# A change to a kernel

A Trainium2 kernel in raw Bass. Each change is traced through the code before it is run; then its result is given, and at the end why.

## The inputs

From the reference program:

~~~python
kernel_name = 'mk_flamingo_gated_d2_seqx_r8_3fe86b'
~~~

The reference program's inputs, by name, type and shape:

~~~text
x: float32 [16, 128, 256]
ctx_2048: float32 [16, 128, 256]
itok_BxS_0_1023: int32 [16, 128]
g_xattn: float32 [2]
g_ffn: float32 [2]
L0_xattn_ssm_kernel: float32 [16, 256]
L0_xattn_D: float32 [16]
L0_ffn_Wr: float32 [16, 256]
L0_ffn_bias: float32 [16]
L0_ffn_Wg: float32 [16, 256, 128]
L0_ffn_Wu: float32 [16, 256, 128]
L0_ffn_Wd: float32 [16, 128, 256]
L0_ffn_sWg: float32 [256, 128]
L0_ffn_sWu: float32 [256, 128]
L0_ffn_sWd: float32 [128, 256]
L1_xattn_W_kvc: float32 [256, 64]
L1_xattn_W_dq: float32 [256, 96]
L1_xattn_W_uq: float32 [96, 2048]
L1_xattn_W_qr: float32 [96, 1024]
L1_xattn_W_uk: float32 [64, 2048]
L1_xattn_W_kr: float32 [64, 64]
L1_xattn_W_uv: float32 [64, 2048]
L1_xattn_W_o: float32 [2048, 256]
L1_ffn_w1: float32 [682, 256]
L1_ffn_w3: float32 [682, 256]
L1_ffn_w2: float32 [256, 682]
~~~

## The kernel

This version passes the check below. Parts that the changes do not touch are left out, as marked.

~~~python
import concourse.bass as bass
from concourse import mybir
from contextlib import ExitStack
B, S, D = 16, 128, 256
NT = 16
DK = D // 128
E, I = 16, 128
NH0, HD0 = 16, 8
NB = 47
H, HD, KVC, QC, R = 16, 128, 64, 96, 64
HID = 682
NC = (HID + 127) // 128
# ... lines 13 to 17 left out
NEG = -1e30
LOOKBACK = 8
# ... lines 20 to 23 left out
C_ID, C_COS, C_SIN, C_K4 = 0, 128, 256, 384
C_TRI, C_THR, C_IOTA, C_BLK, C_UP = 512, 768, 784, 800, 800 + NB
C_J = C_UP + 128
C_B = C_J + HD0
C_P = C_B + B
NCF = C_P + 1
def flamingo_kernel(nc, x, ctxd, segT, gates, ssm, ssmD, WrT, rbias, Wg, Wu, Wd, sWg, sWu, sWd,
# ... lines 31 to 38 left out
    with ctx:
        def sb(name, shape, dt=f32):
            return ctx.enter_context(nc.sbuf_tensor(name, shape, dt))
        def sem(name):
            return ctx.enter_context(nc.semaphore(name))
        cf = sb("cf", [128, NCF])
        cb = sb("cb", [128, 256], bf16)
        ident, cosT, sinT = cf[:, C_ID:C_ID + 128], cf[:, C_COS:C_COS + 128], cf[:, C_SIN:C_SIN + 128]
        identb, trib = cb[:, 0:128], cb[:, 128:256]
        onesb = sb("onesb", [128, 128], bf16)
        onesf = sb("onesf", [128, 128])
        X = sb("X", [128, NT, D])
        XN = sb("XN", [128, NT, D])
        CT = sb("CT", [128, DK, NT, 128])
        QT = sb("QT", [128, DK, NT, 128])
# ... lines 54 to 58 left out
        Wr = sb("Wr", [128, DK, E])
# ... lines 60 to 64 left out
        R2 = sb("R2", [128, 1536])
        CW = sb("CW", [128, H // 2, D])
# ... lines 67 to 75 left out
        zk = sb("zk", [NH0, 384])
        dsb = sb("dsb", [NH0, 1])
        small = sb("small", [128, 64])
        small2 = sb("small2", [128, 128])
        wc = sb("wc", [128, 2, NT])
# ... lines 81 to 83 left out
        eid = sb("eid", [128, NB], i32)
        segi = sb("segi", [128, B], i32)
        segf = sb("segf", [128, B])
        AR = sb("AR", [128, 15872])
        def ar(lo, n):
            return AR[:, lo:lo + n]
        T = ar(0, 4096).rearrange("p (h l) -> p h l", h=NH0)
        kv = ar(8192, 2 * DK * NPAIR * B).rearrange("p (u k n) -> p u k n", u=2, k=DK)
        o = 8192 + 2 * DK * NPAIR * B
        prod = ar(o, 2 * DK * 64 * B).rearrange("p (u k n) -> p u k n", u=2, k=DK)
        K01 = ar(0, 2048).rearrange("p (b s) -> p b s", b=B)
        K10 = ar(2048, 2048).rearrange("p (b s) -> p b s", b=B)
        KVr = ar(4096, 1024).rearrange("p (b c) -> p b c", b=B)
        maskb = ar(5120, 1024).bitcast(bf16).rearrange("p (b k) -> p b k", b=B)
        RT = ar(6144, 2048)
        SG = 8192
        uqT = ar(SG, H * QC).rearrange("p (h c) -> p h c", h=H)
        ukT = ar(SG + 1536, H * KVC).rearrange("p (h c) -> p h c", h=H)
        uvT = ar(SG + 2560, H * KVC).rearrange("p (h c) -> p h c", h=H)
        wo = ar(SG + 3584, H * D).rearrange("p (h d) -> p h d", h=H)
        XNf = XN[:, :, :].rearrange("p t d -> p (t d)")
# ... lines 105 to 107 left out
        hh = XNf[:, 1792:2048].rearrange("p (u d) -> p u d", u=2)
        hT = XNf[:, 2048:2304].rearrange("p (u d) -> p u d", u=2)
        yb = XNf[:, 2304:3328].rearrange("p (u d) -> p u d", u=4)
# ... lines 111 to 119 stand in the diff
        Q = WE[:, 0:2048].rearrange("p (u h n) -> p u h n", u=2, h=2)
        P = WE[:, 2048:4096].rearrange("p (u i k) -> p u i k", u=2, i=8)
        PT = WE[:, 4096:6144].rearrange("p (u i k) -> p u i k", u=2, i=8)
        ra = WE[:, 6144:7168].rearrange("p (u n) -> p u n", u=2)
        rbm = WE[:, 7168:8192].rearrange("p (u n) -> p u n", u=2)
        CTf = CT[:, :, :, :].rearrange("p k t n -> p (k t n)")
        QTf = QT[:, :, :, :].rearrange("p k t n -> p (k t n)")
# ... lines 127 to 130 left out
        w1f = ar(SG, DK * HID).rearrange("p (k n) -> p k n", k=DK)
        w3f = ar(SG + DK * HID, DK * HID).rearrange("p (k n) -> p k n", k=DK)
        w2f = ar(SG + 2 * DK * HID, NC * D).rearrange("p (c d) -> p c d", c=NC)
        o = SG + 2 * DK * HID + NC * D
        w1q = ar(o, HID).bitcast(bf16).rearrange("p (k n) -> p k n", k=DK)
        w3q = ar(o + HID, HID).bitcast(bf16).rearrange("p (k n) -> p k n", k=DK)
        w2q = ar(o + 2 * HID, NC * D // 2).bitcast(bf16).rearrange("p (c d) -> p c d", c=NC)
# ... lines 138 to 146 left out
        wtmp = RT[:, 0:1536]
        rs = R2[:, 0:16].rearrange("p (u i) -> p u i", u=2)
        nm = R2[:, 16:32].rearrange("p (u i) -> p u i", u=2)
        mx = R2[:, 32:48].rearrange("p (u i) -> p u i", u=2)
        ri = R2[:, 48:64].rearrange("p (u i) -> p u i", u=2)
        PSt = ctx.enter_context(nc.psum_tensor("PS", [128, 8, 512], f32))
        def bank(k, n=1):
            return PSt[:, k, :] if n == 1 else PSt[:, k:k + n, :]
        Xn = nc.dram_tensor("Xn", [NT * 128, D], f32, kind="Internal").ap()
        YG = nc.dram_tensor("YG", [NB * 128, D], f32, kind="Internal").ap()
        Z = nc.dram_tensor("Z", [NH0, 384], f32, kind="Internal").ap()
# ... lines 158 to 167 left out
        s.x2 = sem("x2")
        s.x3 = sem("x3")
        s.yg0 = sem("yg0")
# ... lines 171 to 179 stand in the diff
        s.seg = sem("seg")
        s.xn2 = sem("xn2")
        s.xn_out = sem("xn_out")
        s.out_ready = sem("out_ready")
        s.sh_res = sem("sh_res")
# ... lines 185 to 187 left out
        s.qr_w = sem("qr_w")
        s.res2 = sem("res2")
        s.w_ffn = sem("w_ffn")
# ... lines 191 to 198 stand in the diff
        s.x_xp = sem("x_xp")
# ... lines 200 to 207 stand in the diff
        s.sh_silu = sem("sh_silu")
        s.xg_xp = sem("xg_xp")
        s.gu_ready = sem("gu_ready")
# ... lines 211 to 242 left out
        s.dn_ready = sem("dn_ready")
        s.g_hi = sem("g_hi")
        s.kv_ready = sem("kv_ready")
# ... lines 246 to 260 stand in the diff
        s.slots = sem("slots")
        s.slotsB = sem("slotsB")
        s.h_T = sem("h_T")
# ... lines 264 to 276 left out
        s.mask = sem("mask")
        s.kr_sb = sem("kr_sb")
        s.scale_sb = sem("scale_sb")
        s.scale_r = sem("scale_r")
        s.ternary = sem("ternary")
# ... lines 282 to 287 stand in the diff
        s.d_stats = sem("d_stats")
        s.rstd4 = sem("rstd4")
        s.rope_mul = sem("rope_mul")
# ... lines 291 to 298 stand in the diff
        ctx_in = [s.ctx0, s.ctx1, s.ctx2, s.ctx3]
        x_in = [s.x0, s.x1, s.x2, s.x3]
        yg_out = [s.yg0, s.yg1, s.yg2, s.yg3]
        block = ctx.enter_context(nc.Block())
        @block.sync
# ... lines 304 to 320 stand in the diff
                             (sWgu[:, :, 1, :], sWu.rearrange("(k p) c -> p k c", p=128)),
                             (sWdn[:, :], sWd)):
                sp.dma_start(dst, src).then_inc(s.shared_w, 16)
            for k in range(DK):
                for c, w in ((0, Wg), (1, Wu)):
                    sp.dma_start(WGU[:, k, :, c * I:(c + 1) * I],
                                 w.rearrange("e (k p) c -> k p e c", p=128)[k]).then_inc(s.moe_w, 16)
            sp.dma_start(WD, Wd.rearrange("e p d -> p e d")).then_inc(s.moe_w, 16)
            for a in range(2):
                sp.dma_start(Wk2[:, :, a, :], Wkvc.rearrange("(k p) c -> p k c", p=128)).then_inc(s.ab_w, 16)
                sp.dma_start(Wkr2[:, a, :], Wkr).then_inc(s.ab_w, 16)
            sp.dma_start(Wdqs[:, :, :], Wdq.rearrange("(k p) c -> p k c", p=128)).then_inc(s.ab_w, 16)
            sp.dma_start(segi[:, :], segT).then_inc(s.seg, 16)
            for t in range(NT):
                sp.wait_ge(s.xn2, t + 1)
                sp.dma_start(Xn[t * 128:(t + 1) * 128, :], XN[:, t, :]).then_inc(s.xn_out, 16)
            sp.wait_ge(s.out_ready, NT)
            for dst, src in ((uqT, WuqT), (ukT, WukT), (uvT, WuvT), (wo, Wo)):
                sp.dma_start(dst, src.rearrange("(h p) c -> p h c", p=128)).then_inc(s.ab_w, 16)
            for c in range(4):
                sp.wait_ge(s.sh_res, c + 1)
                for j in range(HD0):
                    dst = Xm.rearrange("b (h j) d -> j b h d", j=HD0)[j]
                    sp.dma_start(dst[:, 4 * c:4 * c + 4, :], X[j * B:(j + 1) * B, 4 * c:4 * c + 4, :]).then_inc(s.xm_out, 16)
            sp.wait_ge(s.xm_out, 4 * HD0 * 16)
            sp.dma_start(X[:, :, :], Xm.rearrange("b s d -> s b d")).then_inc(s.xin, 16)
            sp.wait_ge(s.y_blk, NB)
            sp.dma_start(WRA, Wqr).then_inc(s.qr_w, 16)
            sp.wait_ge(s.res2, B)
            sp.dma_start(w1f, w1T.rearrange("(k p) n -> p k n", p=128)).then_inc(s.w_ffn, 16)
            sp.dma_start(w3f, w3T.rearrange("(k p) n -> p k n", p=128)).then_inc(s.w_ffn, 16)
            sp.wait_ge(s.w_abs, 1)
            sp.dma_start(w2f[:, 0:NC - 1, :], w2T[0:(NC - 1) * 128, :].rearrange("(c p) d -> p c d", p=128)).then_inc(s.w_ffn, 16)
            sp.dma_start(w2f[0:HID - (NC - 1) * 128, NC - 1, :], w2T[(NC - 1) * 128:HID, :]).then_inc(s.w_ffn, 16)
            for b in range(B):
                sp.wait_ge(s.yout, b + 1)
                sp.dma_start(out[b], X[:, b, :]).then_inc(s.out_dma, 16)
# ... lines 358 to 368 stand in the diff
                                     scale=rstd[:, t:t + 1]).then_inc(signal, 1)
            for c in range(5):
                if c < 4:
# ... lines 372 to 374 left out
                if c >= 1:
                    for u in (2 * c - 2, 2 * c - 1):
                        act.wait_ge(s.x_xp, u + 1)
                        nc.scalar.activation(QT[:, :, 2 * u:2 * u + 2, :].rearrange("p k t n -> p t k n"),
                                             bank(6 + u % 2).rearrange("p (t k n) -> p t k n", t=2, k=DK), ACT.Copy).then_inc(s.x_T, 1)
            act.wait_ge(s.small, 16)
            nc.scalar.activation(tg[:, :], gt[:, :], ACT.Tanh).then_inc(s.tg_ready, 1)
# ... lines 382 to 391 stand in the diff
            for g in range(4):
                act.wait_ge(s.sh_up, g + 1)
                nc.scalar.activation(shs[:, g, :], bank(2 * (g % 2)), ACT.Silu).then_inc(s.sh_silu, 1)
            for n in range(NB + 4):
                if n < NB:
# ... lines 397 to 399 left out
                    nc.scalar.activation(xgT[:, n % 2, :, :], bank(n % 2)[:, 0:256].rearrange("p (k t) -> p k t", k=DK),
                                         ACT.Copy).then_inc(s.xg_T, 1)
                m = n - 1
                if 0 <= m < NB:
# ... lines 404 to 411 left out
            def latent(g, c):
                if c < 2:
                    act.wait_ge(s.xn3_xp, 2 * g + c + 1)
                    nc.scalar.activation(xbT[:, :, c * 256:(c + 1) * 256], bank(4).rearrange("p (k n) -> p k n", k=DK),
                                         ACT.Copy).then_inc(s.xn3_T, 1)
                else:
                    act.wait_ge(s.qc_ready, g + 1)
                    nc.scalar.activation(qc[g % 2], bank(4)[0:QC, :], ACT.Copy).then_inc(s.qc_sb, 1)
            def q_nope(u):
# ... lines 421 to 423 left out
                nc.scalar.activation(Q[0:64, u % 2, 0, :], bank(2)[0:64, :], ACT.Copy)
                nc.scalar.activation(Q[64:128, u % 2, 1, :], bank(2)[64:128, :], ACT.Copy).then_inc(s.q_n, 1)
# ... lines 426 to 434 left out
            for c in range(2):
                act.wait_ge(s.ab_ready, c + 1)
                nc.scalar.activation(WN[:, 4 * c:4 * c + 4, :, :], bank(4 + c)[0:QC, :].rearrange("p (m a c) -> p m a c", a=2, c=KVC),
                                     ACT.Copy).then_inc(s.ab_sb, 1)
            for c in range(4):
                act.wait_ge(s.cw_ready, c + 1)
                nc.scalar.activation(CW[:, 2 * c:2 * c + 2, :], bank(6 + c % 2).rearrange("p (m d) -> p m d", m=2),
                                     ACT.Copy).then_inc(s.cw_sb, 1)
            for c in range(2):
                act.wait_ge(s.kt_ready, c + 1)
                nc.scalar.activation(KVr[:, 8 * c:8 * c + 8, :], bank(6 + c).rearrange("p (b c) -> p b c", b=8), ACT.Copy).then_inc(s.kt_sb, 1)
            def split_rows(g, t):
# ... lines 447 to 449 left out
                nc.scalar.activation(xp[g % 2][0][:, :, t * 256:(t + 1) * 256],
                                     bank(t if g else 4).rearrange("p (k n) -> p k n", k=DK), ACT.Copy).then_inc(s.split_hi, 1)
# ... lines 452 to 455 left out
            for u in range(33):
                g, m = u // 8, u % 8
                if u >= 1:
# ... lines 459 to 461 left out
                    nc.scalar.activation(PT[:, (u - 1) % 2, 0:4, :], bank(5).rearrange("p (i q) -> p i q", i=4), ACT.Copy).then_inc(s.pt_a, 1)
# ... lines 463 to 472 left out
                if u >= 1:
# ... lines 474 to 476 left out
                    nc.scalar.activation(OT[(u - 1) // 8 % 2][:, (u - 1) % 8, :, :], bank(7).rearrange("p (b q) -> p b q", b=4),
                                         ACT.Copy).then_inc(s.ot_ready, 1)
# ... lines 479 to 488 left out
            for n in range(4 * NC):
# ... lines 490 to 499 left out
                nc.scalar.activation(gs[g % 2][0][0:m, c, :], gg[0:m, n % 2, :], ACT.Copy).then_inc(s.g_hi, 1)
                if c in (1, 2) and g < 3:
                    split_rows(g + 1, c - 1)
        @block.tensor
# ... lines 504 to 510 stand in the diff
                    pe.wait_ge(s.x_T, u - 1)
                for t in range(2):
                    for k in range(DK):
                        ins = tr(bank(6 + u % 2)[:, (2 * t + k) * 128:(2 * t + k + 1) * 128],
                                 XN[:, 2 * u + t, k * 128:(k + 1) * 128], ident)
                ins.then_inc(s.x_xp, 1)
            def conv(h):
                pe.wait_ge(s.kv_ready, h + 1)
                if h % 4 == 0:
                    pe.wait_ge(toep[h // 4], 16)
                if h >= 2:
                    pe.wait_ge(s.prod_raw, h - 1)
                p = 3 * (h % 2)
                for lo, dst, n0, n in ((0, bank(p)[:, 0:PA * B], 0, PA * B), (0, bank(p + 2)[:, 0:PB * B], PA * B, PB * B),
                                       (1, bank(p + 1)[:, 0:PA * B], 0, PA * B),
                                       (1, bank(p + 2)[:, PB * B:2 * PB * B], PA * B, PB * B)):
                    for k in range(lo + 1):
                        ins = mm(dst, T[:, h, (lo - k) * 128:(lo - k + 1) * 128], kv[:, h % 2, k, n0:n0 + n],
                                 start=(k == 0), stop=(k == lo))
                ins.then_inc(s.y_ready, 1)
            def token_sum(t):
                pe.wait_ge(s.prod_ready, t + 1)
# ... lines 533 to 573 stand in the diff
                    for k in range(DK):
# ... lines 575 to 601 stand in the diff
                ins = mm(bank(6)[:, v * B:(v + 1) * B], SP4[:, v, :], cf[:, C_B:C_B + B], start=True, stop=True)
            ins.then_inc(s.spread_ps, 1)
# ... lines 604 to 606 left out
            pe.wait_ge(s.sh_res, 4)
            experts = {}
            for n in range(NB + 3):
                if n < NB:
# ... lines 611 to 613 left out
                    for k in range(DK):
                        ins = tr(bank(n % 2)[:, k * 128:(k + 1) * 128], xg[:, n % 4, k * 128:(k + 1) * 128], ident)
                    ins.then_inc(s.xg_xp, 1)
                m = n - 1
                if 0 <= m < NB:
                    e = pe.value_load(eid[0:1, m:m + 1], min_val=0, max_val=E - 1)
# ... lines 620 to 623 left out
                    for k in range(DK):
                        ins = mm(bank(2 + m % 2)[:, 0:2 * I], xgT[:, m % 2, k, :], WGU[:, k, bass.ds(e, 1), :].rearrange("p e c -> p (e c)"),
# ... lines 626 to 628 left out
                if 0 <= m < NB:
# ... lines 630 to 632 left out
                    tr(bank(4 + m % 2)[:, 0:I], hh[:, m % 2, :], ident).then_inc(s.h_xp, 1)
# ... lines 634 to 661 left out
            def project(u):
# ... lines 663 to 667 left out
                mm(bank(2), WN[:, m, :, :].rearrange("p a c -> p (a c)"), qc[g % 2], start=True, stop=True).then_inc(s.proj_n, 1)
                if u:
                    pe.wait_ge(s.rope_read, u)
                mm(bank(3), WRA[:, m, :, :].rearrange("p a c -> p (a c)"), qc[g % 2], start=True, stop=True).then_inc(s.proj, 1)
# ... lines 672 to 709 left out
            pe.wait_ge(s.y_sb, NB)
# ... lines 711 to 723 left out
            for c in range(4):
                if c >= 2:
                    pe.wait_ge(s.cw_sb, c - 1)
                for i in range(4):
                    h = 4 * c + i
                    lo = 64 * (h % 2)
# ... lines 730 to 777 left out
            pe.wait_ge(s.mask, 2)
# ... lines 779 to 783 left out
            for u in range(33):
# ... lines 785 to 811 left out
                if u == FFN_SCALE:
                    pe.wait_ge(s.abs_sum, 3)
                    pe.wait_ge(s.res3, u - 8)
                    mm(bank(4)[:, 0:3], onesf[:, :], small[:, 32:35], start=True, stop=True).then_inc(s.scale_r, 1)
# ... lines 816 to 844 left out
        def _(pool):
# ... lines 846 to 851 left out
            def rsqrt(lo, n, wait, value, signal, shifted=False):
                pool.wait_ge(wait, value)
                nc.gpsimd.tensor_scalar(rstd[:, lo:lo + n], mv[:, lo:lo + n, 1], LN_EPS, None, ALU.add).then_inc(s.pool, 1)
                done[0] += 1
                pool.wait_ge(s.pool, done[0])
                ins = tt(rstd[:, lo:lo + n], rstd[:, lo:lo + n], mhalf[:, lo:lo + n], ALU.pow)
                if not shifted:
                    ins.then_inc(signal, 1)
                    return
                ins.then_inc(s.pool, 1)
                nc.gpsimd.tensor_scalar(shift[:, lo:lo + n], mv[:, lo:lo + n, 0], -1.0, None, ALU.mult).then_inc(s.pool, 1)
                done[0] += 2
                pool.wait_ge(s.pool, done[0])
                tt(shift[:, lo:lo + n], shift[:, lo:lo + n], rstd[:, lo:lo + n], ALU.mult).then_inc(signal, n)
            def products(h):
                pool.wait_ge(ctx_in[h // 4], 16)
                if h >= 2:
                    pool.wait_ge(s.y_ready, h - 1)
                for i in range(HD0):
                    n = i + 1
                    c = CT[:, :, h, :]
                    ins = tt(kv[:, h % 2, :, pair(i) * B:(pair(i) + n) * B].rearrange("p k (j b) -> p k j b", b=B),
                             c[:, :, 0:n * B].rearrange("p k (j b) -> p k j b", b=B),
                             c[:, :, i * B:(i + 1) * B].unsqueeze(2).to_broadcast([128, DK, n, B]), ALU.mult)
                ins.then_inc(s.kv_ready, 1)
            rsqrt(0, 4, s.ln1_stats, 1, s.rstd1, True)
            products(0)
            rsqrt(4, 4, s.ln1_stats, 2, s.rstd1, True)
            products(1)
            for c in (2, 3):
                rsqrt(4 * c, 4, s.ln1_stats, c + 1, s.rstd1, True)
# ... lines 883 to 890 stand in the diff
                if n >= 4:
                    pool.wait_ge(s.xg_xp, n - 3)
                pool.indirect_dma_start(out=xg[:, n % 4, :], out_offset=None, in_=Xn,
                                        in_offset=bass.IndirectOffsetOnAxis(ap=tok[:, n:n + 1], axis=0)).then_inc(xg_in[n % 4], 16)
            for i in range(4):
                pool.wait_ge(yg_out[i], 16 * ((NB - i + 3) // 4))
            pool.wait_ge(s.slotsB, 1)
            def gather(b):
                if b >= 4:
                    pool.wait_ge(s.res2, b - 3)
                for q in range(2):
                    pool.indirect_dma_start(out=gb[:, b % 4, q, :], out_offset=None, in_=YG,
                                            in_offset=bass.IndirectOffsetOnAxis(ap=slotB[:, q, b:b + 1], axis=0)).then_inc(gat[b % 4], 16)
            for b in range(4):
                gather(b)
            for b in range(4):
                rsqrt(b, 1, s.ln3_stats, b + 1, s.rstd3)
            for u in range(32):
                v = u - 2
                if 0 <= v < 24 and v % 8 < 4:
                    b = 4 * (v // 8 + 1) + v % 8
                    rsqrt(b, 1, s.ln3_stats, b + 1, s.rstd3)
                    pool.wait_ge(s.rstd3, b + 1)
                if v in (17, 25):
                    rsqrt(v // 8 * 4 - 8, 4, s.d_stats, v // 8 - 1, s.rstd4)
# ... lines 916 to 928 left out
            rsqrt(8, 4, s.d_stats, 3, s.rstd4)
            for n in range(4 * NC):
# ... lines 931 to 934 left out
                if n == NC - 1:
                    rsqrt(12, 4, s.d_stats, 4, s.rstd4)
        @block.vector
        def _(dve):
            tt = nc.vector.tensor_tensor
            ts = nc.vector.tensor_scalar
# ... lines 941 to 943 left out
            def link(ins):
                steps[0] += 1
                ins.then_inc(s.dve, 1)
                dve.wait_ge(s.dve, steps[0])
            def stats(t, wait_last, signal):
                link(nc.vector.bn_stats(st[:, t, :], X[:, t, :]))
                ins = nc.vector.bn_aggr(mv[:, t, :], st[:, t, :])
                if signal is not None:
# ... lines 952 to 965 stand in the diff
            L = RT[:, 0:256].rearrange("p (t e) -> p t e", t=NT)
            for h in range(NT + 1):
                if h < NT:
# ... lines 969 to 973 left out
                    pr = prod[:, h % 2, :, :].rearrange("p k (i j b) -> p k i j b", i=HD0, j=HD0)
                    q = QT[:, :, h, :].rearrange("p k (i b) -> p k i b", b=B)
                    p = 3 * (h % 2)
                    for i in range(HD0):
# ... lines 978 to 983 left out
                        ins = tt(pr[:, :, i, 0:i + 1, :], y, q[:, :, i, :].unsqueeze(2).to_broadcast([128, DK, i + 1, B]), ALU.mult)
                        if i:
                            ins = tt(pr[:, :, 0:i, i, :], y[:, :, 0:i, :], q[:, :, 0:i, :], ALU.mult)
                    ins.then_inc(s.prod_raw, 1)
                t = h - 1
                if 0 <= t < NT:
# ... lines 990 to 992 left out
                    stt(X[:, t, :], bank(6 + t % 2)[:, 0:256], tg[:, 0:1], X[:, t, :], ALU.mult, ALU.add).then_inc(s.res1, 1)
                if h < NT:
                    dve.wait_ge(s.prod_raw, h + 1)
                    tt(prod[:, h % 2, :, 0:512], prod[:, h % 2, :, 0:512], prod[:, h % 2, :, 512:1024], ALU.add).then_inc(s.prod_ready, 1)
                if 0 <= t < NT:
                    dve.wait_ge(s.res1, t + 1)
                    stats(t, None, s.ln2_stats)
            dve.wait_ge(s.lg_ready, 1)
            dve.wait_ge(s.shared_w, 5 * 16)
            tt(L, bank(4)[:, 0:256].rearrange("p (t e) -> p t e", t=NT), rb[:, :].unsqueeze(1).to_broadcast([128, NT, E]),
               ALU.add).then_inc(s.lg_sb, 1)
            dve.wait_ge(s.lg_sb, 1)
# ... lines 1005 to 1009 left out
            def shared_h(g):
                dve.wait_ge(s.sh_silu, g + 1)
                tt(shs[:, g, :], shs[:, g, :], bank(2 * (g % 2) + 1), ALU.mult).then_inc(s.sh_h, 1)
            link(red(m16, L, AX, ALU.max))
            tt(L, L, ob(m16), ALU.subtract).then_inc(s.max_sub, 1)
# ... lines 1015 to 1017 left out
            link(tt(L, L, ob(s16), ALU.mult))
            top = R2[:, 0:128].rearrange("p (t v) -> p t v", t=NT)
            idx = R2[:, 128:256].bitcast(u32).rearrange("p (t v) -> p t v", t=NT)
# ... lines 1021 to 1023 left out
            shared_h(0)
# ... lines 1025 to 1027 left out
            idf = R2[:, 256:288].rearrange("p (v t) -> p v t", v=2)
            link(nc.vector.tensor_copy(idf.rearrange("p v t -> p t v"), idx[:, :, 0:2]))
            oh = RT[:, 256:768].rearrange("p (v t e) -> p v t e", v=2, t=NT)
            for v in range(2):
                ins = tt(oh[:, v], ob(idf[:, v, :]), mb(cf[:, C_IOTA:C_IOTA + 16]), ALU.is_equal)
            link(ins)
            Mb = RT[:, 768:896].bitcast(bf16).rearrange("p (t e) -> p t e", t=NT)
            tt(Mb, oh[:, 0], oh[:, 1], ALU.add).then_inc(s.onehot, 1)
            shared_h(1)
            link(tt(m16, top[:, :, 0], top[:, :, 1], ALU.add))
            link(ts(m16, m16, W_EPS, None, ALU.add))
            link(nc.vector.reciprocal(m16, m16))
            link(ts(m16, m16, tg[:, 2:3], None, ALU.mult))
            for v in range(2):
                ins = tt(wc[:, v, :], top[:, :, v], m16, ALU.mult)
            link(ins)
            dve.wait_ge(s.counts, 1)
            rank = bank(6)[:, 0:256].rearrange("p (t e) -> p t e", t=NT)
            Rb = R2[:, 320:592].rearrange("p (t e) -> p t e", t=NT + 1)
# ... lines 1047 to 1052 stand in the diff
            link(red(nb_, tmp, AX, ALU.add))
            link(tt(tmp, cf[:, C_TRI:C_TRI + 256].rearrange("p (a b) -> p a b", a=16), mb(nb_), ALU.mult))
            link(red(sb_, tmp, AX, ALU.add))
            link(tt(en_, sb_, nb_, ALU.add))
# ... lines 1057 to 1066 stand in the diff
            link(ts(bits[:, 1], slot[:, :, :], 7, None, ALU.logical_shift_right))
# ... lines 1068 to 1101 stand in the diff
                    t = 4 * g + 2 * c
                    ins = stt(X[:, t:t + 2, :], bank((4, 0, 2, 4)[g] + c).rearrange("p (t d) -> p t d", t=2), tg[:, 2:3],
                              X[:, t:t + 2, :], ALU.mult, ALU.add)
                ins.then_inc(s.sh_res, 1)
            dve.wait_ge(s.spread_ps, 1)
# ... lines 1107 to 1121 stand in the diff
                    if n >= 2:
                        dve.wait_ge(s.h_xp, n - 1)
                    tt(hh[:, n % 2, :], sg[:, n % 2, :], bank(2 + n % 2)[:, I:2 * I], ALU.mult).then_inc(s.h_ready, 1)
                m = n - 1
                if 0 <= m < NB:
# ... lines 1127 to 1131 left out
                if 0 <= m < NB:
# ... lines 1133 to 1136 left out
            def combine(b):
# ... lines 1138 to 1140 left out
                link(stt(X[:, b, :], gb[:, b % 4, 0, :], wcB[:, 0, b:b + 1], X[:, b, :], ALU.mult, ALU.add))
                stt(X[:, b, :], gb[:, b % 4, 1, :], wcB[:, 1, b:b + 1], X[:, b, :], ALU.mult, ALU.add).then_inc(s.res2, 1)
# ... lines 1143 to 1149 left out
            def rope(u):
# ... lines 1151 to 1153 left out
                for dst, w in ((rbm, sinT), (ra, cosT)):
                    ins = tt(dst[:, u % 2, :].rearrange("p (b s) -> p b s", b=4), bank(3).rearrange("p (b s) -> p b s", b=4),
                             w.unsqueeze(1).to_broadcast([128, 4, 128]), ALU.mult)
# ... lines 1157 to 1159 left out
            def residual(i, b3):
# ... lines 1161 to 1163 left out
                stt(x_, bank(b3)[:, 0:128], tg[:, 1:2], x_, ALU.mult, ALU.add).then_inc(s.res3, 1)
# ... lines 1165 to 1168 left out
            def scales():
                dve.wait_ge(s.scale_r, 1)
                ts(sc, bank(4)[:, 0:3], 1.0 / (HID * D), None, ALU.mult).then_inc(s.scale_sb, 1)
                dve.wait_ge(s.scale_sb, 1)
                link(ts(small[:, 43:46], sc, 0.5, None, ALU.mult))
                link(ts(small[:, 46:49], sc, -0.5, None, ALU.mult))
                link(tt(small[:, 49:50], sc[:, 2:3], tg[:, 3:4], ALU.mult))
            def ternary(i, half):
                w, q, n = ((w1f, w1q, DK * HID), (w3f, w3q, DK * HID), (w2f, w2q, NC * D))[i]
                w, q = w.rearrange("p k n -> p (k n)"), q.rearrange("p k n -> p (k n)")
                low = wtmp[:, 0:n]
                if not half:
                    link(ts(low, w, small[:, 46 + i:47 + i], None, ALU.is_lt))
# ... lines 1182 to 1187 stand in the diff
                    ins = tt(R2[:, z * 512:(z + 1) * 512].rearrange("p (b s) -> p b s", b=4),
                             bank(2 + c % 2).rearrange("p (b s) -> p b s", b=4), w.unsqueeze(1).to_broadcast([128, 4, 128]), ALU.mult)
                ins.then_inc(s.kr_mul, 1)
                dve.wait_ge(s.kr_mul, c + 1)
                link(nc.vector.stream_shuffle(R2[:, 512:1024], R2[:, 512:1024], PARTNER))
                for lo, dst in ((64, K01), (0, K10)):
                    ins = tt(dst[lo:lo + 64, 4 * c:4 * c + 4, :].rearrange("p b s -> p (b s)"), R2[lo:lo + 64, 0:512],
                             R2[lo:lo + 64, 512:1024], ALU.add)
# ... lines 1196 to 1203 left out
            def split_rows(g, t):
                h = slice(t * 256, (t + 1) * 256)
                dve.wait_ge(s.split_hi, 2 * g + t + 1)
                tt(xp[g % 2][1][:, :, h], bank(t if g else 4).rearrange("p (k n) -> p k n", k=DK), xp[g % 2][0][:, :, h],
                   ALU.subtract).then_inc(s.split_lo, 1)
            def low_part(n):
# ... lines 1210 to 1212 left out
                tt(gs[g % 2][2][0:m, c, :], gr[0:m, c % 2, :], gs[g % 2][1][0:m, c, :], ALU.subtract).then_inc(s.g_lo, 1)
            def output(g, b, b3):
                dve.wait_ge(s.dn_ready, 4 * g + b + 1)
                stt(X[:, 4 * g + b, :], bank(b3)[:, 0:D], small[:, 49:50], X[:, 4 * g + b, :], ALU.mult, ALU.add).then_inc(s.yout, 1)
# ... lines 1217 to 1222 left out
            for u in range(33):
                if u < 32:
                    dve.wait_ge(s.s_ready, u + 1)
                    link(red(mx[:, u % 2, :], bank(0, 2).rearrange("p a (i k) -> p (a i) k", i=4), AX, ALU.max))
                    ts(nm[:, u % 2, :], mx[:, u % 2, :], -SCALE, None, ALU.mult).then_inc(s.max_ready, 1)
# ... lines 1228 to 1242 left out
                if u < 32:
                    dve.wait_ge(s.exp_done, u + 1)
                    link(nc.vector.reciprocal(ri[:, u % 2, :], rs[:, u % 2, :]))
                    tt(P[:, u % 2], P[:, u % 2], ri[:, u % 2, :].unsqueeze(2).to_broadcast([128, 8, 128]), ALU.mult).then_inc(s.p_norm, 1)
# ... lines 1247 to 1254 left out
            for n in range(4 * NC):
# ... lines 1256 to 1258 left out
                stt(gg[0:m, n % 2, :], bank(3 + 2 * (n % 2))[0:m, :], sc[0:m, 1:2], sl[0:m, n % 2, :], ALU.mult, ALU.mult).then_inc(s.g_ready, 1)
# ... lines 1260 to 1262 left out
                tt(gr[0:m, c % 2, :], gg[0:m, n % 2, :], gs[g % 2][0][0:m, c, :], ALU.subtract).then_inc(s.g_r, 1)
# ... lines 1264 to 1280 left out
def _constants():
    import numpy as np
    p = np.arange(128)
    cf = np.zeros((128, NCF), np.float32)
# ... lines 1285 to 1300 left out
def kernel(x, ctx_2048, itok_BxS_0_1023, g_xattn, g_ffn, L0_xattn_ssm_kernel, L0_xattn_D, L0_ffn_Wr, L0_ffn_bias,
# ... lines 1302 to 1316 left out
    cf = _constants()
# ... lines 1318 to 1335 left out
~~~

## The check

Each version is built for the chip and then run in the instruction-level simulator with its race detector on. The run must end, and the outputs must be finite and agree with the reference within bounds. A version can fail by a data race, a semaphore race, a deadlock, NaN or inf, wrong values, a read of memory that it has not written, or a refusal by the build. The simulator fills memory that was never written with NaN and refuses most reads of bytes that still belong to an earlier tile. The race detector takes semaphore waits and drains, with what follows from them, as order. Queue order serves between TensorE's matmuls and transposes, except in the row-tile case below; on another engine it does not order a compute instruction's write after an earlier compute instruction's read, whatever the distance. It also counts as data races, when nothing orders them, two engines on one PSUM bank and 32-partition quadrant, reads included; two matmuls from different row tiles of one tiling mode into one bank and quadrant; and two Pool instructions in which different Q7 cores both read or both write the same 16 partitions, the cores being counted from each operand's start partition. A wait on an engine's compute instruction covers its earlier compute instructions. Most reads of SBUF or PSUM bytes last written under another tensor's name are refused, padding included.

## Change 1, to the kernel above

~~~diff
--- before.py
+++ after.py
@@ -111,9 +111,10 @@
         gb = RT.rearrange("p (u s d) -> p u s d", u=4, s=2)
         place = ar(0, 2048).bitcast(bf16).rearrange("p (v t n) -> p v t n", v=2, t=NT)
         shs = ar(2048, 2048).rearrange("p (u n) -> p u n", u=4)
-        blkT = ar(4096, 16 * NB).bitcast(bf16).rearrange("p (v t n) -> p v t n", v=2, t=NT)
-        blkP = ar(4096 + 16 * NB, 16 * NB).bitcast(bf16).rearrange("p (v t n) -> p v t n", v=2, t=NT)
+        CWf = CW[:, :, :].rearrange("p m d -> p (m d)")
+        blkTP = CWf[:, 0:32 * NB].bitcast(bf16).rearrange("p (v t z n) -> p v t z n", v=2, t=NT, z=2)
         blk1 = RT[:, 1024:1024 + 16 * NB].bitcast(bf16).rearrange("p (v t n) -> p v t n", v=2, t=NT)
+        slf = R2[:, 288:320].rearrange("p (v t) -> p v t", v=2)
         posf = small2[:, 0:32].rearrange("p (v t) -> p v t", v=2)
         blkf = small2[:, 32:64].rearrange("p (v t) -> p v t", v=2)
         SP4 = R2[:, 1024:1536].rearrange("p (v n) -> p v n", v=4)
@@ -171,9 +172,10 @@
         s.yg1 = sem("yg1")
         s.yg2 = sem("yg2")
         s.yg3 = sem("yg3")
-        s.const = sem("const")
+        s.ident_in = sem("ident_in")
         s.zk_d = sem("zk_d")
         s.zk_out = sem("zk_out")
+        s.const = sem("const")
         s.shared_w = sem("shared_w")
         s.moe_w = sem("moe_w")
         s.ab_w = sem("ab_w")
@@ -191,8 +193,8 @@
         s.w_abs = sem("w_abs")
         s.yout = sem("yout")
         s.out_dma = sem("out_dma")
+        s.ssm = sem("ssm")
         s.zk_set = sem("zk_set")
-        s.ssm = sem("ssm")
         s.small = sem("small")
         s.rstd1 = sem("rstd1")
         s.xn1 = sem("xn1")
@@ -200,8 +202,9 @@
         s.x_T = sem("x_T")
         s.tg_ready = sem("tg_ready")
         s.rstd2 = sem("rstd2")
+        s.res1 = sem("res1")
+        s.xn2_T = sem("xn2_T")
         s.xn2_xp = sem("xn2_xp")
-        s.xn2_T = sem("xn2_T")
         s.max_sub = sem("max_sub")
         s.exp_r = sem("exp_r")
         s.sh_up = sem("sh_up")
@@ -246,15 +249,14 @@
         s.prod_raw = sem("prod_raw")
         s.y_ready = sem("y_ready")
         s.prod_ready = sem("prod_ready")
-        s.ln2_stats = sem("ln2_stats")
+        s.sh_h = sem("sh_h")
+        s.sh_dn = sem("sh_dn")
         s.lg_ready = sem("lg_ready")
-        s.sh_h = sem("sh_h")
         s.onehot = sem("onehot")
         s.counts = sem("counts")
+        s.lg_sb = sem("lg_sb")
         s.places = sem("places")
         s.tok_ps = sem("tok_ps")
-        s.lg_sb = sem("lg_sb")
-        s.sh_dn = sem("sh_dn")
         s.spread = sem("spread")
         s.cnt_read = sem("cnt_read")
         s.spread_ps = sem("spread_ps")
@@ -282,6 +284,8 @@
         s.memsets = sem("memsets")
         s.pool = sem("pool")
         s.ln1_stats = sem("ln1_stats")
+        s.ln2_stats = sem("ln2_stats")
+        s.pos = sem("pos")
         s.tokens = sem("tokens")
         s.ln3_stats = sem("ln3_stats")
         s.rstd3 = sem("rstd3")
@@ -291,8 +295,6 @@
         s.g_r = sem("g_r")
         s.g_mid = sem("g_mid")
         s.dve = sem("dve")
-        s.res1 = sem("res1")
-        s.pos = sem("pos")
         xg_in = [sem(f"xg_in{i}") for i in range(4)]
         toep = [sem(f"toep{i}") for i in range(4)]
         gat = [sem(f"gat{i}") for i in range(4)]
@@ -304,17 +306,27 @@
         def _(sp):
             def rows_in(c):
                 sp.dma_start(X[:, 4 * c:4 * c + 4, :], x[:, 4 * c:4 * c + 4, :]).then_inc(x_in[c], 16)
+            def context_in(c):
+                sp.dma_start(CT[:, :, 4 * c:4 * c + 4, :], ctxd[:, :, 4 * c:4 * c + 4, :]).then_inc(ctx_in[c], 16)
+            def toeplitz_in(c):
+                src = bass.AP(Z.tensor, 384 * 4 * c, [[1, 128], [384, 4], [1, 256]])
+                sp.dma_start(T[:, 4 * c:4 * c + 4, :], src).then_inc(toep[c], 16)
             rows_in(0)
-            sp.dma_start(cf[:, :], constf).then_inc(s.const, 16)
+            sp.dma_start(ident, constf[:, C_ID:C_ID + 128]).then_inc(s.ident_in, 16)
             sp.wait_ge(s.zk_d, 1)
             sp.dma_start(Z, zk[:, :]).then_inc(s.zk_out, 16)
             rows_in(1)
             sp.wait_ge(s.zk_out, 16)
-            for c in range(4):
-                src = bass.AP(Z.tensor, 384 * 4 * c, [[1, 128], [384, 4], [1, 256]])
-                sp.dma_start(T[:, 4 * c:4 * c + 4, :], src).then_inc(toep[c], 16)
-                if 1 <= c < 3:
-                    rows_in(c + 1)
+            toeplitz_in(0)
+            rows_in(2)
+            context_in(1)
+            rows_in(3)
+            toeplitz_in(1)
+            context_in(2)
+            sp.dma_start(cf[:, C_ID + 128:], constf[:, C_ID + 128:]).then_inc(s.const, 16)
+            toeplitz_in(2)
+            context_in(3)
+            toeplitz_in(3)
             for dst, src in ((rb[:, :], rbias.unsqueeze(0).to_broadcast([128, E])),
                              (Wr[:, :, :], WrT.rearrange("(k p) e -> p k e", p=128)),
                              (sWgu[:, :, 0, :], sWg.rearrange("(k p) c -> p k c", p=128)),
@@ -358,11 +370,10 @@
             sp.wait_ge(s.out_dma, B * 16)
         @block.scalar
         def _(act):
+            act.dma_start(dsb[:, :], ssmD.unsqueeze(1)).then_inc(s.ssm, 16)
             act.wait_ge(s.zk_set, 1)
             act.dma_start(zk[:, 127:383], ssm).then_inc(s.ssm, 16)
-            act.dma_start(dsb[:, :], ssmD.unsqueeze(1)).then_inc(s.ssm, 16)
-            for c in range(4):
-                act.dma_start(CT[:, :, 4 * c:4 * c + 4, :], ctxd[:, :, 4 * c:4 * c + 4, :]).then_inc(ctx_in[c], 16)
+            act.dma_start(CT[:, :, 0:4, :], ctxd[:, :, 0:4, :]).then_inc(ctx_in[0], 16)
             act.dma_start(gt[:, :], gates.unsqueeze(0).to_broadcast([128, 4])).then_inc(s.small, 16)
             def normalise(t, signal):
                 nc.scalar.activation(XN[:, t, :], X[:, t, :], ACT.Identity, bias=shift[:, t:t + 1],
@@ -382,10 +393,14 @@
             for t in range(NT):
                 act.wait_ge(s.rstd2, t + 1)
                 normalise(t, s.xn2)
-            for u in range(NT // 2):
-                act.wait_ge(s.xn2_xp, u + 1)
+                if 3 <= t < NT - 1:
+                    act.wait_ge(s.res1, t + 2)
+                    nc.scalar.activation(QT[:, :, t - 3, :], bank(6 + (t + 1) % 2)[:, 256:512].rearrange("p (k n) -> p k n", k=DK),
+                                         ACT.Copy).then_inc(s.xn2_T, 1)
+            for u in (6, 7):
+                act.wait_ge(s.xn2_xp, u - 5)
                 nc.scalar.activation(QT[:, :, 2 * u:2 * u + 2, :],
-                                     bank(u % 4).rearrange("p (t k n) -> p k t n", t=2, k=DK), ACT.Copy).then_inc(s.xn2_T, 1)
+                                     bank(u - 1).rearrange("p (t k n) -> p k t n", t=2, k=DK), ACT.Copy).then_inc(s.xn2_T, 1)
             act.wait_ge(s.max_sub, 1)
             L = RT[:, 0:256]
             nc.scalar.activation(L, L, ACT.Exp).then_inc(s.exp_r, 1)
@@ -504,7 +519,7 @@
         def _(pe):
             mm = nc.tensor.matmul
             tr = nc.tensor.transpose
-            pe.wait_ge(s.const, 16)
+            pe.wait_ge(s.ident_in, 16)
             def transpose_rows(u):
                 pe.wait_ge(s.xn1, 2 * u + 2)
                 if u >= 2:
@@ -533,41 +548,33 @@
                 if t == 0:
                     pe.wait_ge(s.x_T, NT // 2)
                 if t >= 2:
-                    pe.wait_ge(s.ln2_stats, t - 1)
+                    pe.wait_ge(s.res1, t - 1)
+                if t >= 6:
+                    pe.wait_ge(s.xn2_T, t - 5)
+                if t >= 4:
+                    pe.wait_ge(s.xn2, t - 3)
+                    for k in range(DK):
+                        tr(bank(6 + t % 2)[:, 256 + k * 128:256 + (k + 1) * 128], XN[:, t - 4, k * 128:(k + 1) * 128], ident)
                 for k in range(DK):
                     for i in range(4):
                         ins = mm(bank(6 + t % 2)[:, k * 128:(k + 1) * 128], prod[:, t % 2, k, i * 128:(i + 1) * 128], ident,
                                  start=(i == 0), stop=(i == 3))
                 ins.then_inc(s.out_ready, 1)
-            for u in range(4):
-                transpose_rows(u)
+            transpose_rows(0)
+            transpose_rows(1)
             for h in range(NT + 1):
                 if h < NT:
                     conv(h)
-                if h == 0:
-                    for u in range(4, NT // 2):
-                        transpose_rows(u)
+                for u in ((2, 3, 4, 5), (6, 7))[h] if h < 2 else ():
+                    transpose_rows(u)
                 if h >= 1:
                     token_sum(h - 1)
-            pe.wait_ge(s.prod_raw, NT)
-            pe.wait_ge(s.shared_w, 5 * 16)
-            for u in range(NT // 2 + 2):
-                if u < NT // 2:
-                    pe.wait_ge(s.xn2, 2 * u + 2)
-                    if u >= 4:
-                        pe.wait_ge(s.xn2_T, u - 3)
-                    for t in range(2):
-                        for k in range(DK):
-                            ins = tr(bank(u % 4)[:, (2 * t + k) * 128:(2 * t + k + 1) * 128], XN[:, 2 * u + t, k * 128:(k + 1) * 128], ident)
-                    ins.then_inc(s.xn2_xp, 1)
-                if u >= 2:
-                    pe.wait_ge(s.xn2_T, u - 1)
-                    for t in range(2 * u - 4, 2 * u - 2):
-                        for k in range(DK):
-                            ins = mm(bank(4)[:, t * E:(t + 1) * E], QT[:, k, t, :], Wr[:, k, :], start=(k == 0), stop=(k == DK - 1))
-            ins.then_inc(s.lg_ready, 1)
-            Mb = RT[:, 768:896].bitcast(bf16)
-            for g in range(4):
+            def logits(lo, hi):
+                for t in range(lo, hi):
+                    for k in range(DK):
+                        ins = mm(bank(4)[:, t * E:(t + 1) * E], QT[:, k, t, :], Wr[:, k, :], start=(k == 0), stop=(k == DK - 1))
+                return ins
+            def shared_up(g):
                 if g >= 2:
                     pe.wait_ge(s.sh_h, g - 1)
                 for c in range(2):
@@ -575,27 +582,47 @@
                         ins = mm(bank(2 * (g % 2) + c), sWgu[:, k, c, :], QT[:, k, 4 * g:4 * g + 4, :].rearrange("p t n -> p (t n)"),
                                  start=(k == 0), stop=(k == DK - 1))
                 ins.then_inc(s.sh_up, 1)
-                if g == 1:
-                    pe.wait_ge(s.onehot, 1)
-                    mm(bank(6)[:, 0:256], trib, Mb, start=True, stop=True)
-                    mm(bank(6)[:, 256:512], onesb[:, :], Mb, start=True, stop=True).then_inc(s.counts, 1)
-            pe.wait_ge(s.places, 1)
-            for z, w in enumerate((blkT, blkP)):
-                for v in range(2):
-                    for t in range(NT):
-                        ins = mm(bank(7)[:, z * NB:(z + 1) * NB], place[:, v, t, :], w[:, v, t, :],
-                                 start=(v == 0 and t == 0), stop=(v == 1 and t == NT - 1))
-            ins.then_inc(s.tok_ps, 1)
-            pe.wait_ge(s.lg_sb, 1)
-            for g in range(4):
+            def shared_down(g):
                 pe.wait_ge(s.sh_h, (1, 3, 4, 4)[g])
-                if g == 3:
-                    pe.wait_ge(s.sh_res, 1)
                 for t in range(4):
                     b4 = (4, 0, 2, 4)[g] + t // 2
                     ins = mm(bank(b4)[:, (t % 2) * 256:(t % 2 + 1) * 256], shs[:, g, t * 128:(t + 1) * 128], sWdn[:, :],
                              start=True, stop=True)
                 ins.then_inc(s.sh_dn, 1)
+            pe.wait_ge(s.prod_raw, NT)
+            pe.wait_ge(s.shared_w, 5 * 16)
+            pe.wait_ge(s.xn2_T, NT - 4)
+            logits(0, NT - 4)
+            shared_up(0)
+            for u in (6, 7):
+                pe.wait_ge(s.xn2, 2 * u + 2)
+                if u == 7:
+                    pe.wait_ge(s.res1, NT - 1)
+                for t in range(2):
+                    for k in range(DK):
+                        ins = tr(bank(u - 1)[:, (2 * t + k) * 128:(2 * t + k + 1) * 128], XN[:, 2 * u + t, k * 128:(k + 1) * 128], ident)
+                ins.then_inc(s.xn2_xp, 1)
+            pe.wait_ge(s.xn2_T, NT - 2)
+            logits(NT - 4, NT).then_inc(s.lg_ready, 1)
+            shared_up(1)
+            Mb = RT[:, 768:896].bitcast(bf16)
+            pe.wait_ge(s.onehot, 1)
+            mm(bank(6)[:, 0:256], trib, Mb, start=True, stop=True)
+            mm(bank(6)[:, 256:512], onesb[:, :], Mb, start=True, stop=True).then_inc(s.counts, 1)
+            shared_up(2)
+            shared_up(3)
+            pe.wait_ge(s.lg_sb, 1)
+            for g in range(3):
+                shared_down(g)
+            pe.wait_ge(s.res1, NT)
+            for v in range(2):
+                pe.wait_ge(s.places, v + 1)
+                for t in range(NT):
+                    ins = mm(bank(7)[:, 0:2 * NB], place[:, v, t, :], blkTP[:, v, t, :, :].rearrange("p z n -> p (z n)"),
+                             start=(v == 0 and t == 0), stop=(v == 1 and t == NT - 1))
+            ins.then_inc(s.tok_ps, 1)
+            pe.wait_ge(s.sh_res, 1)
+            shared_down(3)
             pe.wait_ge(s.spread, 1)
             pe.wait_ge(s.cnt_read, 1)
             for v in range(4):
@@ -883,8 +910,16 @@
             for h in range(NT):
                 if h + 2 < NT:
                     products(h + 2)
-                if h % 2:
-                    rsqrt(h - 1, 2, s.ln2_stats, h + 1, s.rstd2, True)
+                if h % 2 and h >= 3:
+                    rsqrt(h - 3, 2, s.ln2_stats, h - 1, s.rstd2, True)
+            rsqrt(NT - 2, 2, s.ln2_stats, NT, s.rstd2, True)
+            pool.wait_ge(s.pos, 1)
+            for v in range(4):
+                src = slf[:, v, :] if v < 2 else wc[:, v - 2, :]
+                ins = tt(SP4[:, v, :].rearrange("p (h j) -> p h j", j=HD0), src.unsqueeze(2).to_broadcast([128, NT, HD0]),
+                         cf[:, C_J:C_J + HD0].unsqueeze(1).to_broadcast([128, NT, HD0]), ALU.mult)
+            ins.then_inc(s.spread, 1)
+            pool.wait_ge(s.spread, 1)
             pool.wait_ge(s.xn_out, NT * 16)
             pool.wait_ge(s.tokens, 1)
             for n in range(NB):
@@ -952,14 +987,14 @@
                     ins.then_inc(signal, 1)
             def normalise(t, dst):
                 return ts(dst, X[:, t, :], mv[:, t, 0:1], rstd[:, t:t + 1], ALU.subtract, ALU.mult)
-            link(nc.vector.memset(zk[:, :], 0.0))
-            nc.vector.tensor_copy(dsb[:, :], zk[:, 0:1]).then_inc(s.zk_set, 1)
+            nc.vector.memset(zk[:, :], 0.0).then_inc(s.zk_set, 1)
             dve.wait_ge(s.ssm, 32)
             tt(zk[:, 127:128], zk[:, 127:128], dsb[:, :], ALU.add).then_inc(s.zk_d, 1)
             for c in range(4):
                 dve.wait_ge(x_in[c], 16)
                 for t in range(4 * c, 4 * c + 4):
                     stats(t, None, s.ln1_stats if t == 4 * c + 3 else None)
+            dve.wait_ge(s.ident_in, 16)
             dve.wait_ge(s.const, 16)
             link(nc.vector.tensor_copy(identb, ident))
             link(nc.vector.tensor_copy(trib, cf[:, C_UP:C_UP + 128]))
@@ -1047,6 +1082,7 @@
             link(nc.vector.memset(Rb[:, 0, :], 0.0))
             for t in range(NT):
                 link(tt(Rb[:, t + 1, :], bank(6)[:, 256 + t * 16:272 + t * 16], Rb[:, t, :], ALU.add))
+            shared_h(2)
             tmp = R2[:, 640:896].rearrange("p (a b) -> p a b", a=16)
             nb_, sb_, en_ = small[:, 0:16], small[:, 16:32], small[:, 48:64]
             link(tt(tmp, ob(Rb[:, NT, :]), mb(cf[:, C_THR:C_THR + 16]), ALU.is_gt))
@@ -1057,10 +1093,10 @@
             link(stt(Rb[:, 0:NT, :], mb(sb_), 128.0, Rb[:, 0:NT, :], ALU.mult, ALU.add))
             tt(Rb[:, 0:NT, :], rank, Rb[:, 0:NT, :], ALU.add).then_inc(s.cnt_read, 1)
             dve.wait_ge(s.cnt_read, 1)
-            slf = R2[:, 288:320].rearrange("p (v t) -> p v t", v=2)
             for v in range(2):
                 link(tt(tmp, oh[:, v], Rb[:, 0:NT, :], ALU.mult))
                 link(red(slf[:, v, :], tmp, AX, ALU.add))
+            shared_h(3)
             link(nc.vector.tensor_copy(slot[:, :, :], slf))
             bits = small2[:, 64:128].bitcast(i32).rearrange("p (a v t) -> p a v t", a=2, v=2)
             ts(bits[:, 0], slot[:, :, :], 127, None, ALU.bitwise_and)
@@ -1068,34 +1104,28 @@
             ts(posf, bits[:, 0], float(LOOKBACK // 2), None, ALU.add)
             nc.vector.tensor_copy(blkf, bits[:, 1]).then_inc(s.pos, 1)
             dve.wait_ge(s.pos, 1)
+            dve.wait_ge(s.sh_h, 4)
             blk_c = cf[:, C_BLK:C_BLK + NB].unsqueeze(1).to_broadcast([128, 32, NB])
             flat = "p v t n -> p (v t) n"
             link(tt(blk1.rearrange(flat), blk_c, blkf.rearrange("p v t -> p (v t)").unsqueeze(2).to_broadcast([128, 32, NB]), ALU.is_equal))
-            tt(place.rearrange(flat), cf[:, C_K4:C_K4 + 128].unsqueeze(1).to_broadcast([128, 32, 128]),
-               posf.rearrange("p v t -> p (v t)").unsqueeze(2).to_broadcast([128, 32, 128]), ALU.is_equal)
             for v in range(2):
-                tt(blkT[:, v], blk1[:, v], cf[:, C_IOTA:C_IOTA + NT].unsqueeze(2).to_broadcast([128, NT, NB]), ALU.mult)
-            ts(blkP, blk1, cf[:, C_P:C_P + 1], None, ALU.mult).then_inc(s.places, 1)
-            shared_h(2)
+                tt(blkTP[:, v, :, 0, :], blk1[:, v], cf[:, C_IOTA:C_IOTA + NT].unsqueeze(2).to_broadcast([128, NT, NB]), ALU.mult)
+                ts(blkTP[:, v, :, 1, :], blk1[:, v], cf[:, C_P:C_P + 1], None, ALU.mult)
+            for v in range(2):
+                tt(place[:, v], cf[:, C_K4:C_K4 + 128].unsqueeze(1).to_broadcast([128, NT, 128]),
+                   posf[:, v, :].unsqueeze(2).to_broadcast([128, NT, 128]), ALU.is_equal).then_inc(s.places, 1)
             part = R2[:, 896:896 + NB]
             dve.wait_ge(s.tok_ps, 1)
             link(nc.vector.tensor_copy(part, bank(7)[:, NB:2 * NB]))
             stt(tok[:, :], bank(7)[:, 0:NB], 128.0, part, ALU.mult, ALU.add).then_inc(s.tokens, 1)
-            for v in range(4):
-                src = slf[:, v, :] if v < 2 else wc[:, v - 2, :]
-                ins = tt(SP4[:, v, :].rearrange("p (h j) -> p h j", j=HD0), src.unsqueeze(2).to_broadcast([128, NT, HD0]),
-                         cf[:, C_J:C_J + HD0].unsqueeze(1).to_broadcast([128, NT, HD0]), ALU.mult)
-            ins.then_inc(s.spread, 1)
-            dve.wait_ge(s.spread, 1)
             tb = R2[:, 0:NB * E].rearrange("p (n e) -> p n e", e=E)
             ef = R2[:, 768:768 + NB]
+            dve.wait_ge(s.spread, 1)
             link(tt(tb, en_.unsqueeze(1).to_broadcast([128, NB, E]), cf[:, C_BLK:C_BLK + NB].unsqueeze(2).to_broadcast([128, NB, E]), ALU.is_le))
             link(red(ef, tb, AX, ALU.add))
             link(ts(ef, ef, float(E - 1), None, ALU.min))
             nc.vector.tensor_copy(eid[:, :], ef).then_inc(s.slots, 1)
             dve.wait_ge(s.slots, 1)
-            shared_h(3)
-            dve.wait_ge(s.sh_h, 4)
             for g in range(4):
                 dve.wait_ge(s.sh_dn, g + 1)
                 for c in range(2):
@@ -1107,15 +1137,6 @@
             nc.vector.tensor_copy(slotB[:, :, :], bank(6)[:, 0:2 * B].rearrange("p (v b) -> p v b", v=2))
             nc.vector.tensor_copy(wcB[:, :, :], bank(6)[:, 2 * B:4 * B].rearrange("p (v b) -> p v b", v=2)).then_inc(s.slotsB, 1)
             dve.wait_ge(s.slotsB, 1)
-            dve.wait_ge(s.seg, 16)
-            link(nc.vector.tensor_copy(segf[:, :], segi[:, :]))
-            for c in range(2):
-                d = R2[:, 0:1024].rearrange("p (b k) -> p b k", b=8)
-                link(tt(d, cf[:, C_K4:C_K4 + 128].unsqueeze(1).to_broadcast([128, 8, 128]),
-                        segf[:, 8 * c:8 * c + 8].unsqueeze(2).to_broadcast([128, 8, 128]), ALU.subtract))
-                link(tt(d, d, d, ALU.mult))
-                ts(maskb[:, 8 * c:8 * c + 8, :], d, (LOOKBACK / 2.0) ** 2, NEG, ALU.is_gt, ALU.mult).then_inc(s.mask, 1)
-                dve.wait_ge(s.mask, c + 1)
             for n in range(NB + 2):
                 if n < NB:
                     dve.wait_ge(s.silu, n + 1)
@@ -1182,6 +1203,15 @@
                     return
                 stt(q, w, small[:, 43 + i:44 + i], low, ALU.is_gt, ALU.subtract).then_inc(s.ternary, 1)
                 dve.wait_ge(s.ternary, i + 1)
+            dve.wait_ge(s.seg, 16)
+            link(nc.vector.tensor_copy(segf[:, :], segi[:, :]))
+            for c in range(2):
+                d = R2[:, 0:1024].rearrange("p (b k) -> p b k", b=8)
+                link(tt(d, cf[:, C_K4:C_K4 + 128].unsqueeze(1).to_broadcast([128, 8, 128]),
+                        segf[:, 8 * c:8 * c + 8].unsqueeze(2).to_broadcast([128, 8, 128]), ALU.subtract))
+                link(tt(d, d, d, ALU.mult))
+                ts(maskb[:, 8 * c:8 * c + 8, :], d, (LOOKBACK / 2.0) ** 2, NEG, ALU.is_gt, ALU.mult).then_inc(s.mask, 1)
+                dve.wait_ge(s.mask, c + 1)
             for c in range(4):
                 dve.wait_ge(s.kr_ready, c + 1)
                 for z, w in enumerate((cosT, sinT)):
~~~

### Trace

**1. Diff walk.**
- Aliases: `blkT`/`blkP` leave AR. `blkTP` goes into CW as `(v t z n)`. `slf` is hoisted, still R2[288:320].
- Semaphores are reordered, and `ident_in` is added.
- SP: `ident` loads alone and the rest of `cf` later. CT chunks 1–3 move to SP, between the Toeplitz loads.
- ACT: the `dsb` load goes first. QT copies are interleaved with the LN2 normalise, from columns 256:512 of banks 6/7. u=6,7 come from banks 5 and 6.
- PE: `token_sum` also transposes XN[t-4]. Logits, shared up/down and the token matmul are re-sequenced.
- Pool: LN2 rsqrt runs one pair later, and SP4 is built here.
- DVE: the `dsb` copy is dropped, `shared_h(2)`/`(3)` come earlier, `places` counts to 2, SP4 is removed, and the mask block is moved.

**2. Start-up loads.** Could `zk` or `dsb` be read too early? `memset(zk).then_inc(s.zk_set, 1)` precedes ACT's DMA into zk[:,127:383]. Both DMAs add 16, and DVE waits for `s.ssm` 32, the full sum, so neither can be partial. `zk_d` then releases SP's write of Z, and `zk_out` 16 precedes every `toeplitz_in`. Each T chunk and each CT chunk has its own semaphore. The Trainium skill's DMA page says completion is not FIFO per issuing engine, and no wait here relies on that.

PE's first operand is `ident`, covered by `ident_in`. DVE waits for both `ident_in` and `const`. Pool's `C_J` and PE's `C_B` reads follow `s.pos` and `s.spread`, which come after DVE's const wait.

**3. PE prologue.** Order: rows 0,1; conv(0); rows 2–5; conv(1); rows 6,7; token_sum(0). conv(1) needs kv_ready 2, which Pool gives after `rsqrt(4,...)` without any PE wait. Rows 4,5 need xn1 12, from `rsqrt(8,...)`, also without a PE wait. ACT copies u=4,5 after normalising 12–15. token_sum(0) waits for x_T 8, so banks 6/7 are free of the row copies. No cycle.

**4. New use of banks 6/7.** token_sum(t) writes bank 6+t%2. ACT at t reads bank 6+(t+1)%2, the one token_sum(t+1) filled with XN[t-3], into `QT[:, :, t-3, :]`: the indices agree.
- t=3: ACT waits for res1 5, so DVE's read of token 4 in bank 6 is over and PE's group is complete. ACT adds xn2_T 1. token_sum(6) waits for res1 5 and `xn2_T, t - 5` = 1.
- t=9: ACT waits for res1 11, adds xn2_T 7, reads bank 6. token_sum(12) waits for xn2_T 7.
- t=14: res1 16, bank 7, XN[11], xn2_T 12.

ACT and DVE therefore never share a bank, and the PE waits precede the transposes. Do the matmul starts at columns 0:128 and 128:256 damage columns 256:512? The PSUM page says `first_mm` clears bits and not data, and the transposes are not accumulated onto. The k=0 group is finished before k=1 starts.

QT[t-3] was read by DVE at h=t-3, long before res1 t+2, so the overwrite is ordered.

**5. Deadlock around the new loop.** token_sum(t) needs xn2_T t-5, hence ACT's normalise of t-3, hence rstd2 t-2.
- t=6: the pair (2,3) comes at Pool h=5, after products(7), which needs y_ready 6 (conv(5), already issued). It needs ln2_stats 4, which DVE gives at h=4.
- t=7: normalise 4 needs pair (4,5) at Pool h=7. products(9) needs y_ready 8 = conv(7), issued before conv(8) and token_sum(7). ln2_stats 6 needs res1 6 = token_sum(5).
- t=15: pair (12,13) at h=15 needs ln2_stats 14, from token_sum(13).

The last pair waits for ln2_stats 16, and no PE work before it needs it. rstd2 totals 16. Nothing circular.

**6. After the loop.** prod_raw 16 frees banks 0–5 of conv reads. `logits(0, 12)` uses bank 4, and shared_up(0) uses 0,1. u=6 writes bank 5. u=7 writes bank 6 after res1 15 and xn2_T 12, so both its readers are finished. ACT waits for xn2_xp u-5 = 1, 2 and reads bank u-1 = 5, 6. xn2_T becomes 14, and logits 12–15 follow. ACT normalises 14 and 15 before those copies, and PE's xn2 waits are 14 and 16: no cycle.

Counts go into bank 6 after xn2_T 14. shared_up(2) waits for sh_h 1 and shared_up(3) for sh_h 2. DVE runs shared_h(1) after `onehot` and before waiting on `counts`, so both can progress.

shared_down(0) takes banks 4,5 after lg_sb and xn2_T 14. shared_down(1) takes 0,1 after sh_h 3, which includes ACT's silu read. shared_down(2) takes 2,3 after sh_h 4. shared_h(3) stands before `places` on DVE, so this wait does not meet the later places wait in a circle. shared_down(3) waits for sh_res 1, which DVE reaches after tok_ps and spread; PE has by then issued tok_ps.

**7. Token matmul.** `blkTP` needs 2·16·2·47 = 3008 bf16, i.e. 1504 of CW's 2048 words. z=0 holds block×t, z=1 block×p, and the flattened rhs is 94 contiguous columns: the same sums in bank 7 columns 0:47 and 47:94. One group, one start, one stop. Both blkTP writes of both v precede the place writes, so `places` 1 covers them. All small integers remain exact in bf16.

Bank 7 is released by res1 16 and xn2_T 12. place overwrites T after the convs; shs at AR 2048 is disjoint. CW is next written by ACT after `cw_ready`, later in PE's queue than these reads. Whether an omitted line aliases CW cannot be seen.

**8. Pool's SP4.** Is slf or wc still in flight? Both are linked before DVE's `s.pos`, for which Pool waits. SP4 is R2[1024:1536], disjoint from DVE's tmp, part, Rb and ef. tb covers R2[0:752], slf included: `dve.wait_ge(s.spread, 1)` stands before it and covers Pool's earlier reads. Operands are SBUF fp32 starting at partition 0, legal for GPSIMD and on the same cores. PE waits for spread and cnt_read before bank 6.

**9. Mask block.** It now stands on DVE right before the `kr_ready` loop. Its R2[0:1024] follows the old tb, ef and part reads, ordered by `slots`. maskb (AR 5120:6144) lies clear of RT and KVr. `s.mask` still precedes the kr writes into R2. PE's `wait_ge(s.mask, 2)` stands near the attention loop, and the mask needs only `seg`. Intervening DVE lines are partly left out; no printed line uses these bytes.

**10. Weighing.** No fault was found. The riskiest new access is ACT's copy out of banks 6/7 beside DVE's residual read. It is closed by `act.wait_ge(s.res1, t + 2)` on one side and `pe.wait_ge(s.xn2_T, t - 5)` on the other. The remaining doubt is hidden aliases of CW and R2. The forecast is that the version passes.

Verdict before the run: it passes the check (chance of passing: 86 in 100).

### Result

The version passed the check.

## Why change 1 passed

A near version failed with a data race:

~~~text
RaceCondition: Single-core race (core 0)
WRITE(R2) without proper synchronization with prior op READ(R2) which is Pool instruction #185, but this WRITE is only synchronized with Pool instructions through #184.
Prior Instruction I-6509 :  PL TensorTensor wait:S[pos]>=1 out=[dt.float32@R2_set+1024:[[1536, 128], [1, 128]]] in=[dt.float32@R2_set+288:[[1536, 128], [1, 16], [0, 8]], dt.float32@cf_set+975:[[1000, 128], [0, 16], [1, 8]]] op=AluOpType.mult 
Current Instruction I-7778 : DVE TensorTensor out=[dt.float32@R2_set:[[1536, 128], [1, 752]]] in=[dt.float32@small_set+48:[[64, 128], [0, 47], [1, 16]], dt.float32@cf_set+800:[[1000, 128], [1, 47], [0, 16]]] op=AluOpType.is_le  update:S[dve]++1
~~~

From that version to this one:

~~~diff
--- before.py
+++ after.py
@@ -1121,4 +1121,5 @@
             tb = R2[:, 0:NB * E].rearrange("p (n e) -> p n e", e=E)
             ef = R2[:, 768:768 + NB]
+            dve.wait_ge(s.spread, 1)
             link(tt(tb, en_.unsqueeze(1).to_broadcast([128, NB, E]), cf[:, C_BLK:C_BLK + NB].unsqueeze(2).to_broadcast([128, NB, E]), ALU.is_le))
             link(red(ef, tb, AX, ALU.add))
~~~

The change moves the SP4 multiplications from DVE to Pool, where they read `slf`, R2[288:320]. DVE soon afterwards writes `tb`, R2[0:752], over those bytes. Without a wait, the two engines' streams are unordered.

`dve.wait_ge(s.spread, 1)` before the `tb` write keeps it right. `s.spread` is incremented by the last of the four Pool multiplications, and by the check's stated rule a wait on an engine's compute instruction covers its earlier compute instructions. So the `slf` reads of v = 0 and 1 are finished.

The near version differs only by lacking that line. Its message names the pair: I-6509, the Pool read at R2+288 into R2+1024 (v = 0), and I-7778, the DVE `is_le` write of 752 elements. DVE was synchronised only through Pool instruction #184, and the reader is #185. The other waits near there, such as `tok_ps`, do not pass through SP4. PE waits on `spread` only later, and `spread_ps` reaches DVE after `tb` is already written.

Before the change DVE itself did these multiplications, and `dve.wait_ge(s.spread, 1)` also stood ahead of `tb`. The rule against such an unordered overwrite comes from the check and the message. The Trainium skill agrees that engines run in parallel and synchronise only through semaphores. Whether the near version gives wrong numbers on a chip is not run.

The trace in hindsight. The forecast was right. Step 8 decided it: it set `tb`, R2[0:752], against `slf` and closed the overlap with `dve.wait_ge(s.spread, 1)`, the very line the near version lacks. Step 10 ranked the bank 6/7 copies as riskiest, and their closing waits hold on a recount: xn2_T reaches 12 in the loop and 14 after u = 6 and 7.

One remark in step 3 is too broad: `rsqrt(8,...)` itself has no PE wait, but ACT reaches the normalises behind xn1 12 only after its `act.wait_ge(s.x_xp, u + 1)` for u = 0 and 1. PE has issued those transposes by then, so the step's finding of no cycle stands. Step 7's hidden CW alias rested on left-out lines. The result settles that doubt for the checked simulator run only.

To carry over. When a computation moves to another engine, check that every later overwrite of its inputs, not just the use of its output, is ordered after its completion; here `slf` is overwritten by `tb`.
